# Attention kernel: second PSUM bank pair for the j = 1 output accumulators in the last image, later evacuation and row sums there, and plain layouts for the split weight and activation tiles

A Trainium2 kernel in Tile, reviewed for correctness before it was run.

## The reference

~~~python
import numpy as np
import jax
import jax.numpy as jnp
def _softmax(x, axis=-1):
    return jax.nn.softmax(x, axis=axis)
def _gelu(x):
    return jax.nn.gelu(x, approximate=True)
def _silu(x):
    return jax.nn.silu(x)
def _sigmoid(x):
    return jax.nn.sigmoid(x)
def _layernorm(x, axis=-1, eps=1e-5):
    m = jnp.mean(x, axis=axis, keepdims=True)
    v = jnp.var(x, axis=axis, keepdims=True)
    return (x - m) / jnp.sqrt(v + eps)
def _scatter_add(tgt, idx, src, axis=0):
    return tgt.at[idx].add(src)
def _segment_sum(src, seg, n):
    return jax.ops.segment_sum(src, seg, n)
kernel_name = 'mk_conv_seq_d1_conv_nhwc256_79adce'
def setup_inputs(seed: int = 0):
    np.random.seed(seed)
    _w = jnp.asarray
    def _rec_inputs():
        import jax
        import jax.numpy as jnp
        _gk = jax.random.key(seed)
        x = -0.0002928 + 1 * jax.random.normal(jax.random.fold_in(_gk, 1), (4, 64, 64, 256), jnp.float32)
        return x
    x = _rec_inputs()
    def _L0_conv_setup():
        import jax, jax.numpy as jnp
        import numpy as np
        key = jax.random.key(seed)
        ks = jax.random.split(key, 8)
        B, W, H, C = (4, 64, 64, 256)
        C2 = C // 2
        s = 0.05
        x = jax.random.normal(ks[0], (B, W, H, C), dtype=jnp.float32)
        Wq = jax.random.normal(ks[1], (C, C2), dtype=jnp.float32) * s
        bq = jax.random.normal(ks[2], (C2,), dtype=jnp.float32) * s
        Wk = jax.random.normal(ks[3], (C, C2), dtype=jnp.float32) * s
        bk = jax.random.normal(ks[4], (C2,), dtype=jnp.float32) * s
        Wv = jax.random.normal(ks[5], (C, C), dtype=jnp.float32) * s
        bv = jax.random.normal(ks[6], (C,), dtype=jnp.float32) * s
        gamma = jnp.array([0.5], dtype=jnp.float32)
        return {'x': x, 'Wq': Wq, 'bq': bq, 'Wk': Wk, 'bk': bk, 'Wv': Wv, 'bv': bv, 'gamma': gamma}
    _L0_conv_all = _L0_conv_setup()
    _L0_conv_in = {k: v for k, v in _L0_conv_all.items() if k in ('Wq', 'bq', 'Wk', 'bk', 'Wv', 'bv', 'gamma', )}
    del _L0_conv_all
    return {
        "x": x,
        "L0_conv_Wq": _L0_conv_in["Wq"],
        "L0_conv_bq": _L0_conv_in["bq"],
        "L0_conv_Wk": _L0_conv_in["Wk"],
        "L0_conv_bk": _L0_conv_in["bk"],
        "L0_conv_Wv": _L0_conv_in["Wv"],
        "L0_conv_bv": _L0_conv_in["bv"],
        "L0_conv_gamma": _L0_conv_in["gamma"],
    }
def reference(x, L0_conv_Wq, L0_conv_bq, L0_conv_Wk, L0_conv_bk, L0_conv_Wv, L0_conv_bv, L0_conv_gamma):
    import jax
    import jax.numpy as jnp
    def _L0_conv_ref(x, Wq, bq, Wk, bk, Wv, bv, gamma):
        import jax, jax.numpy as jnp
        import numpy as np
        B, W, H, C = x.shape
        N = W * H
        q = jnp.einsum('bwhc,cd->bwhd', x, Wq) + bq
        k = jnp.einsum('bwhc,cd->bwhd', x, Wk) + bk
        v = jnp.einsum('bwhc,cd->bwhd', x, Wv) + bv
        pq = q.reshape(B, -1, N)
        pk = k.reshape(B, -1, N)
        pv = v.reshape(B, -1, N)
        energy = jnp.einsum('bcn,bcm->bnm', pq, pk)
        attention = jax.nn.softmax(energy, axis=-1)
        out = jnp.einsum('bcm,bnm->bcn', pv, attention)
        out = out.reshape(B, W, H, C)
        return gamma * out + x
    def _gn(v, G=32, eps=1e-5):
        B_, H_, W_, C_ = v.shape
        g = v.reshape(B_, H_, W_, G, C_ // G)
        m = jnp.mean(g, axis=(1, 2, 4), keepdims=True)
        s = jnp.var(g, axis=(1, 2, 4), keepdims=True)
        return ((g - m) / jnp.sqrt(s + eps)).reshape(v.shape)
    def _ln_c(v, eps=1e-6):
        m = jnp.mean(v, axis=-1, keepdims=True)
        s = jnp.var(v, axis=-1, keepdims=True)
        return (v - m) / jnp.sqrt(s + eps)
    def _ln_t(v, eps=1e-5):
        m = jnp.mean(v, axis=-1, keepdims=True)
        s = jnp.var(v, axis=-1, keepdims=True)
        return (v - m) / jnp.sqrt(s + eps)
    def _to_tokens(v):
        B_, H_, W_, C_ = v.shape
        return v.reshape(B_, H_ * W_, C_)
    def _from_tokens(t, like):
        return t.reshape(like.shape)
    x = _L0_conv_ref(x, L0_conv_Wq, L0_conv_bq, L0_conv_Wk, L0_conv_bk, L0_conv_Wv, L0_conv_bv, L0_conv_gamma)
    return x
~~~

## The kernel before

This version passed the check below.

~~~python
from contextlib import ExitStack
from itertools import cycle
import concourse.bass as bass
import concourse.tile as tile
from concourse import mybir
from concourse.masks import make_identity
from concourse._compat import with_exitstack
F32 = mybir.dt.float32
F32R = mybir.dt.float32r
I32 = mybir.dt.int32
AF = mybir.ActivationFunctionType
ALU = mybir.AluOpType
AX = mybir.AxisListType
PSUM = bass.MemoryType.PSUM
DRAM = bass.MemoryType.DRAM
@with_exitstack
def kernel_body(
    ctx: ExitStack,
    tc: tile.TileContext,
    x: bass.AP,
    wq: bass.AP,
    bq: bass.AP,
    wk: bass.AP,
    bk: bass.AP,
    wv: bass.AP,
    bv: bass.AP,
    gamma: bass.AP,
    out: bass.AP,
):
    nc = tc.nc
    B, W, H, C = x.shape
    P = 128
    N = W * H
    C2 = C // 2
    NM = N // P
    KC = C // P
    NI = NM // 2
    Z_LOW, Z_HIGH = 2.0**-60, 2.0**80
    assert (C, C2, N, KC) == (256, P, 4096, 2)
    def columns(t, nb):
        return t.rearrange("b w h c -> b (w h c)").rearrange(
            "b (a s g f) -> b g a s f", a=P, s=2, f=nb
        )
    XB = 256
    xv = columns(x, XB)
    const = ctx.enter_context(tc.tile_pool(name="const", bufs=1))
    E = 2.0**-12
    UPPER = 1.0 - 2.0**-13
    REST = 1.0 / (1.0 + E)
    NB = 512
    NJ = NB // P
    NG = N // NB
    NU = NM // 2
    STEPS = NG * NU
    LOOK = 2
    xg, og = columns(x, NB), columns(out, NB)
    ident = const.tile([P, P], F32, name="ident")
    ones_r = const.tile([P, P], F32R, name="ones")
    ones = ones_r.bitcast(F32)
    again = const.tile([P, 1], I32, name="again")
    gam3 = const.tile([P, 3], F32, name="gam")
    gam, gam1, gam2 = (gam3[:, i : i + 1] for i in range(3))
    zs = const.tile([P, 1], F32, name="zs")
    rall = const.tile([P, B * NG, NJ], F32, name="rall")
    bias = const.tile([P, 2 * C2], F32, name="bias")
    bvs = const.tile([P, KC], F32, name="bvs")
    with ExitStack() as fast:
        fast.enter_context(tc.manual_schedule())
        pool = lambda name, bufs, **kw: fast.enter_context(
            tc.tile_pool(name=name, bufs=bufs, **kw)
        )
        qkv = pool("qkv", 1)
        ppool = pool("ppool", 2)
        work = pool("work", 2)
        kpool = pool("kpool", 3)
        dram = pool("dram", 2, space=DRAM)
        ps_e = pool("ps_e", 2, space=PSUM)
        ps_p = pool("ps_p", 1, space=PSUM)
        ps_o = pool("ps_o", 1, space=PSUM)
        vall = qkv.tile([P, NU, 3, 2, C], F32R, tag="v", name="v")
        wfs = qkv.tile([P, 6 * KC * C + 32], F32R, tag="wf", name="wf")
        wf = [
            wfs[:, o : o + 3 * KC * C].rearrange("p (f k c) -> p f k c", f=3, k=KC)
            for o in (3 * KC * C + 32, 0)
        ]
        zd, rd = (dram.tile([B * NG, NB], F32, tag=n, name=n, bufs=1) for n in ("zd", "rd"))
        xs4 = work.tile([P, 4, 2, XB], F32, tag="o", name="xs", bufs=1)
        raw = ppool.tile([P, 2, KC, C], F32, tag="x", name="raw")
        scaled = ppool.tile([P, 2, KC, C], F32, tag="x", name="scaled")
        nc.sync.dma_start(xs4[:, 0], xv[0, 0])
        nc.scalar.dma_start(raw[:, 0, :, :C2], wq.rearrange("(k p) d -> p k d", p=P))
        nc.scalar.dma_start(raw[:, 0, :, C2:], wk.rearrange("(k p) d -> p k d", p=P))
        nc.sync.dma_start(raw[:, 1], wv.rearrange("(k p) e -> p k e", p=P))
        nc.gpsimd.memset(zs, 1.0)
        nc.gpsimd.dma_start(bias[:, :C2], bq.partition_broadcast(P))
        nc.gpsimd.dma_start(bias[:, C2:], bk.partition_broadcast(P))
        make_identity(nc, ident)
        nc.vector.tensor_scalar(ones_r, zs.to_broadcast([P, P]), 1.0, None, ALU.mult)
        nc.scalar.activation(zs, zs, AF.Exp)
        wp = ps_e.tile([P, P], F32, tag="e", name="wp")
        for _ in range(6):
            nc.tensor.matmul(wp, ones, ones, start=True, stop=True)
        for eh in range(KC):
            nc.gpsimd.dma_start(bvs[:, eh : eh + 1], bv[eh * P : (eh + 1) * P].unsqueeze(1))
        nc.gpsimd.dma_start(gam, gamma.partition_broadcast(P))
        nc.gpsimd.tensor_scalar(bvs, bvs, REST / E, None, ALU.mult)
        nc.gpsimd.tensor_scalar(gam1, gam, 1.0 + E, None, ALU.mult)
        nc.gpsimd.tensor_scalar(gam2, gam1, 1.0 + E, None, ALU.mult)
        qd, kf, vf, units, loads, now = {}, {}, {}, {}, {}, {}
        active, stores = [], []
        def proceed():
            for pieces in list(active):
                if next(pieces, StopIteration) is StopIteration:
                    active.remove(pieces)
        def split(h, l, d, y, scale=E):
            nc.scalar.activation(h, y, AF.Identity, scale=UPPER * scale)
            yield
            for t, f in ((d, 1.0 / scale + 1.0), (l, 1.0 / scale)):
                nc.vector.scalar_tensor_tensor(t, h.bitcast(F32), -f, y, ALU.mult, ALU.add)
                yield
        def weights(w):
            nc.scalar.mul(scaled[:, w], raw[:, w], E ** -(w + 1))
            yield from split(*(wf[w][:, f] for f in range(3)), scaled[:, w])
        XF = 6 * C + 16
        def image(b):
            for g in range(NG):
                qd[b, g] = dram.tile([P, NJ, 3, P], F32R, tag=f"qd{g}", name=f"qd_{b}_{g}")
            for t in range(NU):
                kf[b, t] = dram.tile([P, 2, 3, P], F32R, tag=f"kf{t}", name=f"kf_{b}_{t}")
                vf[b, t] = dram.tile([P, 3, 2, C], F32R, tag=f"vf{t}", name=f"vf_{b}_{t}")
        def bank(name, shape, b, ring):
            if b:
                tile_ = spare(name, shape)
                now["turn"] += 1
                return tile_
            pool, tag = next(rings[ring])
            return pool.tile(shape, F32, tag=tag, name=name)
        def spare(name, shape):
            pool, tag = now["banks"][now["turn"] % len(now["banks"])]
            return pool.tile(shape, F32, tag=tag, name=name)
        def load_x(b, i):
            if i >= NI:
                return
            if b == 0:
                t = xs4[:, i % 4]
            else:
                t = work.tile([P, 2, XB], F32, tag="xin", name=f"x_{b}_{i}", bufs=1)
            if b or i:
                nc.sync.dma_start(t, xv[b, i])
            loads["x", b, i] = t
        def transposed(b, i):
            xs = loads.pop(("x", b, i))
            tp = units["xt", b, i] = bank(f"xt_{b}_{i}", [P, KC, 2, P], b, 0)
            for k in range(KC):
                for s in range(2):
                    nc.tensor.transpose(tp[:, k, s, :], xs[:, s, k * P : (k + 1) * P], ident)
        def x_forms(b, i):
            y = units.pop(("xt", b, i))
            if b == 0:
                f = ppool.tile([P, XF], F32R, tag="ld", name=f"xf_{b}_{i}")
            else:
                f = work.tile([P, XF], F32R, tag="xf", name=f"xf_{b}_{i}", bufs=1)
            f = f[:, 16 : 16 + 6 * C].rearrange("p (f k s a) -> p f k s a", f=3, k=KC, s=2)
            units["xf", b, i] = f
            h = f[:, 0]
            nc.scalar.activation(h, y, AF.Identity, scale=UPPER)
            yield
            nc.vector.scalar_tensor_tensor(f[:, 2], h.bitcast(F32), 1.0 + E, y, ALU.mult, ALU.subtract)
            yield
            nc.vector.tensor_tensor(f[:, 1], y, h.bitcast(F32), ALU.subtract)
            yield
        def products(b, i, w, fs):
            xf = units["xf", b, i]
            if fs[0] == 2:
                units[w, b, i] = bank(f"qv{w}_{b}_{i}", [P, 2, C], b, 1)
            to = units[w, b, i]
            for f in fs:
                for s in range(2):
                    for k in range(KC):
                        if w:
                            left, right = wf[1][:, f, k, s * P : (s + 1) * P], xf[:, f, k]
                        else:
                            left, right = xf[:, f, k, s, :], wf[0][:, f, k]
                        nc.tensor.matmul(
                            to[:, s, :],
                            left,
                            right.rearrange("p s a -> p (s a)") if w else right,
                            start=(f == 2 and s == k == 0),
                            stop=(f == 1 and k == KC - 1),
                            skip_group_check=True,
                        )
        def biased(i):
            to = units[0, 0, i]
            for f in range(2):
                for s in range(2):
                    nc.tensor.matmul(
                        to[:, s, :], ones_r, bf[:, f, :], start=False, stop=False,
                        skip_group_check=True,
                    )
        def seed_qk(b, i):
            y = units[0, b, i]
            if b == 0:
                nc.scalar.activation(y, y, AF.Identity, scale=REST)
                return
            nc.vector.scalar_tensor_tensor(
                y, y, REST, bias.unsqueeze(1).to_broadcast([P, 2, C]), ALU.mult, ALU.add
            )
        def seed_v(b, i):
            y = units[1, b, i]
            for eh in range(KC):
                nc.scalar.activation(
                    y[:, eh, :], y[:, eh, :], AF.Identity, bias=bvs[:, eh : eh + 1], scale=REST
                )
        def qk_forms(b, i):
            y = units.pop((0, b, i))
            f = work.tile([P, 2, 3, C], F32R, tag="pf", name=f"f_{b}_{i}")
            h = f[:, :, 0, :]
            nc.scalar.activation(h, y, AF.Identity, scale=UPPER / 64)
            yield
            for j, s, op in ((1, -64.0, ALU.add), (2, 64.0 * (1.0 + E), ALU.subtract)):
                nc.vector.scalar_tensor_tensor(f[:, :, j, :], h.bitcast(F32), s, y, ALU.mult, op)
                yield
            for s in range(2):
                stores.append((kf[b, i // 2 + NU // 2 * s][:, i % 2], f[:, s, :, C2:]))
                stores.append((qd[b, i // NJ + NG // 2 * s][:, i % NJ], f[:, s, :, :C2]))
        def v_forms(b, i):
            y = units.pop((1, b, i))
            units.pop(("xf", b, i))
            if b == 0:
                f = vall[:, i]
            else:
                f = work.tile([P, 3, 2, C], F32R, tag="pf", name=f"vf_{b}_{i}")
            yield from split(f[:, 0], f[:, 1], f[:, 2], y)
            if b:
                stores.append((vf[b, i], f))
        def store():
            for to, f in stores:
                nc.gpsimd.dma_start(to, f)
            stores.clear()
        def load_v(b, t):
            nc.gpsimd.dma_start(vall[:, t], vf[b, t])
        def load_q(b, g):
            t = work.tile([P, NJ, 3, P], F32R, tag="q", name=f"q_{b}_{g}")
            nc.gpsimd.dma_start(t, qd[b, g])
            loads["q", b, g] = t
        def load_k(n):
            b, u = divmod(n, STEPS)
            if b < B:
                t = kpool.tile([P, 2, 3, P], F32R, tag="k", name=f"k_{b}_{u}")
                nc.gpsimd.dma_start(t, kf[b, u % NU])
                loads["k", n] = t
        def forms(n, i, f):
            b, u = divmod(n, STEPS)
            return loads["k", n][:, i, f, :], loads["q", b, u // NU][:, :, f, :]
        def cross(n):
            if n >= B * STEPS:
                return
            for i in range(2):
                e = units["e", n, i] = ps_e.tile([P, NB], F32, tag="e", name=f"e_{n}_{i}")
                nc.tensor.matmul(e, *forms(n, i, 2), start=True, stop=False, skip_group_check=True)
                nc.scalar.mul(e, e, -REST)
        def energy(n):
            if n >= B * STEPS:
                return
            if n % NU:
                x = ppool.tile([P, 2, NB], F32, tag="x", name=f"x_{n}")
            else:
                x = ppool.tile([P, 2, NB], F32, tag="s", name=f"s_{n // NU}")
            units[n] = x
            for i in range(2):
                e = units.pop(("e", n, i))
                for f in range(2):
                    nc.tensor.matmul(
                        e, *forms(n, i, f), start=False, stop=(f == 1), skip_group_check=True
                    )
                nc.scalar.activation(x[:, i, :], e, AF.Exp, scale=(1.0 + E) ** 3 / E)
        def upper(n):
            if n >= B * STEPS:
                return
            h = ppool.tile([P, 2, NB], F32R, tag="h", name=f"h_{n}", bufs=3)
            nc.scalar.activation(h, units[n], AF.Identity, scale=UPPER)
            units[n] = units[n], h
        def halves(n):
            if n >= B * STEPS:
                return
            x, h = units[n]
            if n % NU:
                s = now["s"]
                nc.vector.tensor_tensor(s, s, x, ALU.add)
            else:
                now["s"] = x
            ld = ppool.tile([P, 2, 2, NB], F32R, tag="ld", name=f"ld_{n}")
            l, d = ld[:, 0], ld[:, 1]
            nc.vector.tensor_tensor(l, x, h.bitcast(F32), ALU.subtract)
            nc.vector.scalar_tensor_tensor(
                d, h.bitcast(F32), 1.0 + E, x, ALU.mult, ALU.subtract
            )
            if n % NU == NU - 1:
                nc.vector.tensor_tensor(s[:, 0, :], s[:, 0, :], s[:, 1, :], ALU.add)
                now["sum"] = s
            units[n] = h, l, d
        def attend(n, j, order=(0, 1, 2)):
            t = n % NU
            if t == 0:
                for c in "ab":
                    now[c, j] = ps_o.tile([P, NB], F32, tag=f"{c}{j}", name=f"{c}{j}_{n // NU}")
            for f in order:
                to = now["ab"[f == 2], j]
                for i in range(2):
                    nc.tensor.matmul(
                        to,
                        vall[:, t, f, i, j * P : (j + 1) * P],
                        units[n][f][:, i, :],
                        start=(t == 0 and i == 0 and f != 1),
                        stop=(t == NU - 1 and i == 1 and f != 0),
                        skip_group_check=True,
                    )
        def emptied(n, j):
            if j == 0:
                now["o"] = work.tile([P, 2, 2, NB], F32, tag="o", name=f"o_{n // NU}", bufs=1)
            for c, scale in enumerate((gam2, gam1)):
                nc.scalar.activation(
                    now["o"][:, c, j, :], now["ab"[c], j], AF.Identity, scale=scale
                )
        def sum_forms(n):
            s = now["total"] = now["sum"]
            f = work.tile([P, 2, NB], F32R, tag="r", name=f"zf_{n // NU}", bufs=1)
            h, l = now["z"] = f[:, 0, :], f[:, 1, :]
            nc.scalar.activation(h, s[:, 0, :], AF.Identity, scale=UPPER)
            yield
            nc.vector.tensor_tensor(l, s[:, 0, :], h.bitcast(F32), ALU.subtract)
            yield
        def sums(n):
            zp = spare(f"z_{n // NU}", [P, NB])
            for f, x in enumerate(now["z"]):
                nc.tensor.matmul(zp, ones_r, x, start=(f == 0), stop=(f == 1))
            nc.scalar.copy(now["total"][0:1, 0, :], zp[0:1, :])
        def finish(n, o, s):
            b, g = divmod(n, NG)
            r4 = rall[:, n, :]
            row = lambda t: t[n : n + 1, :]
            spread = lambda t: row(t).rearrange("o (p j) -> (o p) j", j=NJ)
            nc.sync.dma_start(row(zd), s[0:1, 0, :])
            yield
            nc.sync.dma_start(r4, spread(zd))
            yield
            yield
            nc.vector.reciprocal(r4, r4)
            yield
            nc.sync.dma_start(spread(rd), r4)
            nc.vector.tensor_tensor(o[:, 0], o[:, 0], o[:, 1], ALU.add)
            yield
            r = work.tile([P, NB], F32, tag="r", name=f"r_{n}", bufs=1)
            nc.sync.dma_start(r, rd[n, :].partition_broadcast(P))
            yield
            yield
            nc.vector.tensor_tensor(
                o[:, 0], o[:, 0], r.unsqueeze(1).to_broadcast([P, 2, NB]), ALU.mult
            )
            yield
            nc.gpsimd.dma_start(o[:, 0], xg[b, g], accum_op=ALU.add)
            yield
            yield
            yield
            nc.sync.dma_start(og[b, g], o[:, 0])
        def inside(ok, r):
            nc.vector.tensor_scalar(ok, r, 1.0 / Z_HIGH, None, ALU.is_ge)
            nc.vector.scalar_tensor_tensor(ok, r, 1.0 / Z_LOW, ok, ALU.is_le, ALU.mult)
        def finish_last(n, xr):
            b, g = B - 1, NG - 1
            attend(n, 0)
            zp = ps_e.tile([P, NJ], F32, tag="e", name="zp")
            for j in range(NJ):
                nc.tensor.matmul(
                    zp[:, j : j + 1], now["sum"][:, 0, j::NJ], ones[:, :1], start=True, stop=True
                )
            r4 = rall[:, B * NG - 1, :]
            nc.vector.reciprocal(r4, zp)
            work_ = ppool.tile([P, 2, NB], F32, tag="x", name="last")
            spread, ok = work_[:, 0].rearrange("p (q j) -> p q j", j=NJ), work_[:, 1, : B * NG * NJ]
            nc.vector.tensor_tensor(
                spread,
                ident.unsqueeze(2).to_broadcast([P, P, NJ]),
                r4.unsqueeze(1).to_broadcast([P, P, NJ]),
                ALU.mult,
            )
            inside(ok, rall.rearrange("p n j -> p (n j)"))
            nc.vector.tensor_reduce(zs, ok, AX.X, ALU.min)
            emptied(n, 0)
            o = now["o"]
            attend(n, 1, (2,))
            rp = ps_e.tile([P, NB], F32, tag="e", name="rp")
            nc.tensor.matmul(rp, ones, work_[:, 0], start=True, stop=True)
            attend(n, 1, (0, 1))
            np_ = ps_p.tile([P, 1], F32, tag="p0", name="np")
            nc.tensor.matmul(np_, ones, zs, start=True, stop=True)
            nc.scalar.activation(o[:, 1, 1, :], now["b", 1], AF.Identity, scale=gam1)
            r = work.tile([P, NB], F32, tag="r", name="r_last", bufs=1)
            nc.scalar.copy(r, rp)
            nc.vector.tensor_tensor(o[:, 0, 0, :], o[:, 0, 0, :], o[:, 1, 0, :], ALU.add)
            nc.vector.tensor_tensor(o[:, 0, 0, :], o[:, 0, 0, :], r, ALU.mult)
            nc.vector.tensor_tensor(xr[:, 0, :], xr[:, 0, :], o[:, 0, 0, :], ALU.add)
            nc.sync.dma_start(og[b, g][:, 0], xr[:, 0, :])
            nc.vector.tensor_tensor(o[:, 1, 1, :], o[:, 1, 1, :], r, ALU.mult)
            nc.vector.tensor_tensor(xr[:, 1, :], xr[:, 1, :], o[:, 1, 1, :], ALU.add)
            nc.vector.scalar_tensor_tensor(o[:, 0, 1, :], now["a", 1], gam2, r, ALU.mult, ALU.mult)
            nc.vector.tensor_tensor(xr[:, 1, :], xr[:, 1, :], o[:, 0, 1, :], ALU.add)
            nc.sync.dma_start(og[b, g][:, 1], xr[:, 1, :])
            nc.vector.tensor_scalar(again, np_, P - 0.5, None, ALU.is_lt)
        R = STEPS // NI
        def step(n, engine):
            b, u = divmod(n, STEPS)
            i, r = divmod(u, R)
            b += 1
            made = now["made"]
            if engine == "pe" and b < B:
                if r == 0:
                    transposed(b, i)
                elif r == 3:
                    products(b, i, 0, (2,))
                elif r == 4:
                    products(b, i, 0, (0, 1))
                elif r == 5:
                    products(b, i, 1, (2,))
                elif r == 6:
                    products(b, i, 1, (0, 1))
            elif engine == "act" and b < B:
                if r == 1:
                    made["x"] = x_forms(b, i)
                    next(made["x"])
                    load_x(b, i + 1)
                elif r == 5:
                    made["qk"] = qk_forms(b, i)
                    next(made["qk"])
                elif r == 6:
                    seed_v(b, i)
                elif r == 7:
                    made["v"] = v_forms(b, i)
                    next(made["v"])
            elif engine == "dve":
                if r == 0 and "v" in made:
                    for _ in made.pop("v"):
                        pass
                if b < B:
                    if r in (1, 2):
                        next(made["x"])
                    elif r == 3:
                        seed_qk(b, i)
                    elif r == 5:
                        next(made["qk"])
                    elif r == 6:
                        for _ in made.pop("qk"):
                            pass
                    elif r == 7:
                        next(made["v"])
        now["made"] = {}
        now["turn"], now["banks"] = 0, [(ps_p, "p0"), (ps_p, "p1")]
        rings = cycle(now["banks"]), cycle([(ps_o, tag) for tag in ("a0", "a1", "b0", "b1")])
        image(0)
        for i in range(4):
            load_x(0, i)
        bf = work.tile([P, XF], F32R, tag="xf", name="bf", bufs=1)
        bf = bf[:, : 2 * C].rearrange("p (f c) -> p f c", f=2)
        transposed(0, 0)
        first = [weights(0), x_forms(0, 0), weights(1)]
        for pieces in first + first:
            next(pieces)
        nc.scalar.activation(bf[:, 0], bias, AF.Identity, scale=UPPER / P)
        for pieces in first:
            next(pieces)
        nc.vector.scalar_tensor_tensor(
            bf[:, 1], bias, 1.0 / P, bf[:, 0].bitcast(F32), ALU.mult, ALU.subtract
        )
        nc.gpsimd.tensor_scalar(bias, bias, REST, None, ALU.mult)
        products(0, 0, 0, (2,))
        products(0, 0, 1, (2,))
        biased(0)
        seed_qk(0, 0)
        seed_v(0, 0)
        transposed(0, 1)
        for _ in x_forms(0, 1):
            pass
        for i in range(NI):
            products(0, i, 0, (0, 1))
            qk = qk_forms(0, i)
            next(qk)
            products(0, i, 1, (0, 1))
            vs = v_forms(0, i)
            next(vs)
            xs = iter(())
            if i + 2 < NI:
                transposed(0, i + 2)
                xs = x_forms(0, i + 2)
                next(xs)
            if i + 1 < NI:
                products(0, i + 1, 0, (2,))
                biased(i + 1)
                seed_qk(0, i + 1)
                products(0, i + 1, 1, (2,))
                seed_v(0, i + 1)
            load_x(0, i + 4)
            for pieces in (qk, vs, xs):
                for _ in pieces:
                    pass
            store()
            if i in (7, 10):
                cross(i // 9)
            elif i in (8, 11):
                energy(i // 9)
            elif i in (9, 12):
                upper(i // 10)
            elif i == 14:
                halves(0)
            if i == 4:
                load_q(0, 0)
            if i in (4, 5, 6):
                load_k(i - 4)
            elif i in (8, 11):
                load_k(3 + i // 9)
        for n in range(B * STEPS):
            b, u = divmod(n, STEPS)
            g, t = divmod(u, NU)
            final = n == B * STEPS - 1
            if n == 0:
                image(1)
                load_x(1, 0)
            if u == STEPS - 5 and b + 2 < B:
                image(b + 2)
                load_x(b + 2, 0)
            if n == B * STEPS - 6:
                xr = ppool.tile([P, 2, NB], F32, tag="s", name="xr")
                nc.sync.dma_start(xr, xg[b, g])
            cross(n + LOOK)
            turn = t == NU - 1 and not final
            if t == 0 and n:
                upper(n + LOOK - 1)
            if turn:
                zf = sum_forms(n)
                next(zf)
            p = n if n < 8 else 2 * n - 8 if n < 12 else n + 4
            step(p, "act")
            if not final:
                attend(n, 0)
            energy(n + LOOK)
            load_k(n + LOOK + 3)
            store()
            if t == 0 and n:
                emptied(n - 1, 1)
            if turn:
                emptied(n, 0)
            else:
                upper(n + LOOK)
            step(p, "pe")
            if t == 0 and n:
                sums(n - 1)
                active.append(finish(n // NU - 1, now["o"], now["total"]))
            halves(n + 1)
            if turn:
                next(zf)
            step(p, "dve")
            if final:
                finish_last(n, xr)
                break
            attend(n, 1)
            if 8 <= n < 12:
                for engine in ("act", "pe", "dve"):
                    step(p + 1, engine)
            if t == 6 and n + NU < B * STEPS:
                load_q(*divmod(n // NU + 1, NG))
            if n >= STEPS - NU + 3 and (n - 3) // NU % NG == NG - 1 and (n - 3) // STEPS + 1 < B:
                load_v((n - 3) // STEPS + 1, (n - 3) % NU)
            proceed()
    NB = 512
    NG = N // NB
    NJ = NB // P
    NP = NM // 2
    with tc.If(nc.values_load(again[0:1, 0:1]) > 0), ExitStack() as general:
        pool = lambda name, bufs, **kw: general.enter_context(
            tc.tile_pool(name=name, bufs=bufs, **kw)
        )
        xpool, xtpool, qkv = pool("gx", 2), pool("gxt", 2), pool("gqkv", 1)
        ppool, work = pool("gp", NP + 2), pool("gw", 1)
        wqk_sb = qkv.tile([P, KC, 2 * C2], F32, tag="wqk", name="wqk_sb")
        nc.sync.dma_start(wqk_sb[:, :, :C2], wq.rearrange("(k p) d -> p k d", p=P))
        nc.sync.dma_start(wqk_sb[:, :, C2:], wk.rearrange("(k p) d -> p k d", p=P))
        wv_sb = qkv.tile([P, KC, C], F32, tag="wv", name="wv_sb")
        nc.sync.dma_start(wv_sb, wv.rearrange("(k p) e -> p k e", p=P))
        bqk_sb = qkv.tile([P, 2 * C2], F32, tag="bqk", name="bqk_sb")
        nc.gpsimd.dma_start(bqk_sb[:, :C2], bq.partition_broadcast(P))
        nc.gpsimd.dma_start(bqk_sb[:, C2:], bk.partition_broadcast(P))
        bv_sb = qkv.tile([P, KC], F32, tag="bv", name="bv_sb")
        for eh in range(KC):
            nc.gpsimd.dma_start(bv_sb[:, eh : eh + 1], bv[eh * P : (eh + 1) * P].unsqueeze(1))
        ps_s = pool("gs", 2, space=PSUM)
        ps_t = pool("gt", 2, space=PSUM)
        ps_o = pool("go", 1, space=PSUM)
        class Projection:
            def __init__(self, b, xpool, psum, xt_out, qk_out, v_out):
                self.b, self.xpool, self.psum = b, xpool, psum
                self.xt_out, self.qk_out, self.v_out = xt_out, qk_out, v_out
                self.xs, self.xt = {}, {}
            def load(self, g):
                if g < NI and g not in self.xs:
                    self.xs[g] = self.xpool.tile([P, 2, XB], F32, tag="x", name=f"x_{self.b}_{g}")
                    nc.sync.dma_start(self.xs[g], xv[self.b, g])
            def transposed(self, i):
                for g in range(i, i + 2):
                    self.load(g)
                pool, tag = self.psum()
                tp = pool.tile([P, KC, 2, P], F32, tag=tag, name=f"xt_{self.b}_{i}")
                for k in range(KC):
                    for s in range(2):
                        nc.tensor.transpose(
                            tp[:, k, s, :],
                            self.xs[i][:, s, k * P : (k + 1) * P],
                            ident,
                        )
                self.xt[i] = self.xt_out(i)
                nc.scalar.copy(self.xt[i], tp)
            def qk(self, i):
                pool, tag = self.psum()
                qk = pool.tile([P, 2, 2 * C2], F32, tag=tag, name=f"qk_{self.b}_{i}")
                for s in range(2):
                    for k in range(KC):
                        nc.tensor.matmul(
                            qk[:, s, :],
                            self.xt[i][:, k, s, :],
                            wqk_sb[:, k, :],
                            start=(k == 0),
                            stop=(k == KC - 1),
                        )
                for dst, o in self.qk_out(i):
                    w = dst.shape[2]
                    nc.vector.tensor_tensor(
                        dst,
                        qk[:, :, o : o + w],
                        bqk_sb[:, o : o + w].unsqueeze(1).to_broadcast([P, 2, w]),
                        ALU.add,
                    )
            def v(self, i):
                pool, tag = self.psum()
                vp = pool.tile([P, KC, C], F32, tag=tag, name=f"v_{self.b}_{i}")
                for eh in range(KC):
                    for k in range(KC):
                        nc.tensor.matmul(
                            vp[:, eh, :],
                            wv_sb[:, k, eh * P : (eh + 1) * P],
                            self.xt[i][:, k].rearrange("p s a -> p (s a)"),
                            start=(k == 0),
                            stop=(k == KC - 1),
                        )
                to, bias, scale = self.v_out(i)
                for eh in range(KC):
                    nc.scalar.activation(
                        to[:, eh, :],
                        vp[:, eh, :],
                        AF.Identity,
                        bias=bias[:, eh : eh + 1],
                        scale=scale,
                    )
        for b in range(B):
            pvT = qkv.tile([P, NM, C], F32, tag="pvT", name=f"gpvT_{b}")
            pq = qkv.tile([P, NM, P], F32, tag="pq", name=f"gpq_{b}")
            pk = qkv.tile([P, NM, P], F32, tag="pk", name=f"gpk_{b}")
            pqf = pq.rearrange("p j d -> p (j d)")
            pr = Projection(
                b,
                xpool,
                lambda: (ps_t, "t"),
                lambda i: xtpool.tile([P, KC, 2, P], F32, tag="xt", name=f"gxt_{b}_{i}"),
                lambda i: ((pq[:, i::NI, :], 0), (pk[:, i::NI, :], C2)),
                lambda i: (pvT[:, 2 * i : 2 * i + 2, :], bv_sb, 1.0),
            )
            for i in range(NI):
                pr.transposed(i)
                pr.qk(i)
                pr.v(i)
            for g in range(NG):
                ps = []
                mx = work.tile([P, 2, NB], F32, tag="mx", name=f"gmx_{b}_{g}")
                for t in range(NP):
                    sp = ps_s.tile([P, 2, NB], F32, tag="s", name=f"gs_{b}_{g}_{t}")
                    for h in range(2):
                        nc.tensor.matmul(
                            sp[:, h, :],
                            pk[:, 2 * t + h, :],
                            pqf[:, g * NB : (g + 1) * NB],
                            start=True,
                            stop=True,
                        )
                    p = ppool.tile([P, 2, NB], F32, tag="p", name=f"gp_{b}_{g}_{t}")
                    nc.scalar.copy(p, sp)
                    ps.append(p)
                    nc.vector.tensor_tensor(mx, mx if t else p, p, ALU.max)
                m1 = work.tile([P, NB], F32, tag="m1", name=f"gm1_{b}_{g}")
                nc.vector.tensor_tensor(m1, mx[:, 0, :], mx[:, 1, :], ALU.max)
                tp = ps_t.tile([P, NJ, P], F32, tag="t", name=f"gmt_{b}_{g}")
                for j in range(NJ):
                    nc.tensor.transpose(tp[:, j, :], m1[:, j * P : (j + 1) * P], ident)
                cm = work.tile([P, NJ], F32, tag="cm", name=f"gcm_{b}_{g}")
                nc.vector.tensor_reduce(cm, tp, AX.X, ALU.max)
                diag = work.tile([P, NJ, P], F32, tag="diag", name=f"gdiag_{b}_{g}")
                nc.vector.tensor_tensor(
                    diag,
                    ident.unsqueeze(1).to_broadcast([P, NJ, P]),
                    cm.unsqueeze(2).to_broadcast([P, NJ, P]),
                    ALU.mult,
                )
                sb = ps_t.tile([P, NB], F32, tag="t", name=f"gsb_{b}_{g}")
                nc.tensor.matmul(
                    sb, ones, diag.rearrange("p j n -> p (j n)"), start=True, stop=True
                )
                shift = work.tile([P, NB], F32, tag="shift", name=f"gshift_{b}_{g}")
                nc.vector.tensor_copy(shift, sb)
                ssum = work.tile([P, 2, NB], F32, tag="ssum", name=f"gssum_{b}_{g}")
                acc = [
                    ps_o.tile([P, NB], F32, tag=f"o{s}", name=f"go{s}_{b}_{g}")
                    for s in range(2)
                ]
                for t, p in enumerate(ps):
                    nc.vector.tensor_tensor(
                        p, p, shift.unsqueeze(1).to_broadcast([P, 2, NB]), ALU.subtract
                    )
                    nc.scalar.activation(p, p, AF.Exp)
                    if t == 0:
                        nc.vector.tensor_copy(ssum, p)
                    else:
                        nc.vector.tensor_tensor(ssum, ssum, p, ALU.add)
                    for h in range(2):
                        for s in range(2):
                            nc.tensor.matmul(
                                acc[s],
                                pvT[:, 2 * t + h, s * P : (s + 1) * P],
                                p[:, h, :],
                                start=(t == h == 0),
                                stop=(2 * t + h == NM - 1),
                            )
                xr = xpool.tile([P, 2, NB], F32, tag="xr", name=f"gxr_{b}_{g}")
                nc.sync.dma_start(xr, xg[b, g])
                nc.vector.tensor_tensor(ssum[:, 0, :], ssum[:, 0, :], ssum[:, 1, :], ALU.add)
                zb = ps_t.tile([P, NB], F32, tag="t", name=f"gzb_{b}_{g}")
                nc.tensor.matmul(zb, ones, ssum[:, 0, :], start=True, stop=True)
                r = work.tile([P, NB], F32, tag="r", name=f"gr_{b}_{g}")
                nc.vector.reciprocal(r, zb)
                for s in range(2):
                    y = work.tile([P, NB], F32, tag="y", name=f"gy_{b}_{g}_{s}")
                    nc.vector.scalar_tensor_tensor(y, r, gam, acc[s], ALU.mult, ALU.mult)
                    nc.vector.tensor_tensor(xr[:, s, :], xr[:, s, :], y, ALU.add)
                nc.sync.dma_start(og[b, g], xr)
_INS = [
    "x", "L0_conv_Wq", "L0_conv_bq", "L0_conv_Wk", "L0_conv_bk",
    "L0_conv_Wv", "L0_conv_bv", "L0_conv_gamma",
]
_OUT = (4, 64, 64, 256)
def kernel(**inputs):
    import numpy as _np
    import concourse.bacc as _bacc
    from concourse.bass_utils import run_bass_kernel_spmd as _run
    nc = _bacc.Bacc("TRN2", target_bir_lowering=False, num_devices=1)
    arrays, args = {}, []
    for name in _INS:
        a = _np.ascontiguousarray(inputs[name])
        arrays[f"in_{name}_dram"] = a
        args.append(
            nc.dram_tensor(
                f"in_{name}_dram", a.shape, mybir.dt.from_np(a.dtype), kind="ExternalInput"
            ).ap()
        )
    args.append(nc.dram_tensor("out_0_dram", _OUT, F32, kind="ExternalOutput").ap())
    with tile.TileContext(nc) as tc:
        kernel_body(tc, *args)
    r = _run(nc, [arrays], core_ids=[0])
    return r.results[0]["out_0_dram"]
~~~

## The change

In the last image no projection work remains, so PSUM tags `p0` and `p1` are free. The change alternates the j = 1 output accumulators between that pair and `a1`/`b1` from one query group to the next. The evacuation and the row-sum matmuls of a finished group can then move one step later, so the tensor engine need not wait at a group change. The padded flat weight and activation buffers also become plain five-dimensional tiles.

~~~diff
--- before.py
+++ after.py
@@ -77,13 +77,9 @@
         ps_e = pool("ps_e", 2, space=PSUM)
         ps_p = pool("ps_p", 1, space=PSUM)
         ps_o = pool("ps_o", 1, space=PSUM)
         vall = qkv.tile([P, NU, 3, 2, C], F32R, tag="v", name="v")
-        wfs = qkv.tile([P, 6 * KC * C + 32], F32R, tag="wf", name="wf")
-        wf = [
-            wfs[:, o : o + 3 * KC * C].rearrange("p (f k c) -> p f k c", f=3, k=KC)
-            for o in (3 * KC * C + 32, 0)
-        ]
+        wf = qkv.tile([P, 2, 3, KC, C], F32R, tag="wf", name="wf")
         zd, rd = (dram.tile([B * NG, NB], F32, tag=n, name=n, bufs=1) for n in ("zd", "rd"))
         xs4 = work.tile([P, 4, 2, XB], F32, tag="o", name="xs", bufs=1)
         raw = ppool.tile([P, 2, KC, C], F32, tag="x", name="raw")
         scaled = ppool.tile([P, 2, KC, C], F32, tag="x", name="scaled")
@@ -119,10 +115,9 @@
                 nc.vector.scalar_tensor_tensor(t, h.bitcast(F32), -f, y, ALU.mult, ALU.add)
                 yield
         def weights(w):
             nc.scalar.mul(scaled[:, w], raw[:, w], E ** -(w + 1))
-            yield from split(*(wf[w][:, f] for f in range(3)), scaled[:, w])
-        XF = 6 * C + 16
+            yield from split(*(wf[:, w, f] for f in range(3)), scaled[:, w])
         def image(b):
             for g in range(NG):
                 qd[b, g] = dram.tile([P, NJ, 3, P], F32R, tag=f"qd{g}", name=f"qd_{b}_{g}")
             for t in range(NU):
@@ -156,12 +151,11 @@
                     nc.tensor.transpose(tp[:, k, s, :], xs[:, s, k * P : (k + 1) * P], ident)
         def x_forms(b, i):
             y = units.pop(("xt", b, i))
             if b == 0:
-                f = ppool.tile([P, XF], F32R, tag="ld", name=f"xf_{b}_{i}")
+                f = ppool.tile([P, 3, KC, 2, P], F32R, tag="ld", name=f"xf_{b}_{i}")
             else:
-                f = work.tile([P, XF], F32R, tag="xf", name=f"xf_{b}_{i}", bufs=1)
-            f = f[:, 16 : 16 + 6 * C].rearrange("p (f k s a) -> p f k s a", f=3, k=KC, s=2)
+                f = work.tile([P, 3, KC, 2, P], F32R, tag="xf", name=f"xf_{b}_{i}", bufs=1)
             units["xf", b, i] = f
             h = f[:, 0]
             nc.scalar.activation(h, y, AF.Identity, scale=UPPER)
             yield
@@ -177,11 +171,11 @@
             for f in fs:
                 for s in range(2):
                     for k in range(KC):
                         if w:
-                            left, right = wf[1][:, f, k, s * P : (s + 1) * P], xf[:, f, k]
+                            left, right = wf[:, 1, f, k, s * P : (s + 1) * P], xf[:, f, k]
                         else:
-                            left, right = xf[:, f, k, s, :], wf[0][:, f, k]
+                            left, right = xf[:, f, k, s, :], wf[:, 0, f, k]
                         nc.tensor.matmul(
                             to[:, s, :],
                             left,
                             right.rearrange("p s a -> p (s a)") if w else right,
@@ -301,10 +295,13 @@
             units[n] = h, l, d
         def attend(n, j, order=(0, 1, 2)):
             t = n % NU
             if t == 0:
-                for c in "ab":
-                    now[c, j] = ps_o.tile([P, NB], F32, tag=f"{c}{j}", name=f"{c}{j}_{n // NU}")
+                for i, c in enumerate("ab"):
+                    pool, tag = ps_o, f"{c}{j}"
+                    if j and n >= (B - 1) * STEPS and n // NU % 2 == 0:
+                        pool, tag = now["banks"][i]
+                    now[c, j] = pool.tile([P, NB], F32, tag=tag, name=f"{c}{j}_{n // NU}")
             for f in order:
                 to = now["ab"[f == 2], j]
                 for i in range(2):
                     nc.tensor.matmul(
@@ -330,9 +327,13 @@
             yield
             nc.vector.tensor_tensor(l, s[:, 0, :], h.bitcast(F32), ALU.subtract)
             yield
         def sums(n):
-            zp = spare(f"z_{n // NU}", [P, NB])
+            if n < (B - 1) * STEPS:
+                zp = spare(f"z_{n // NU}", [P, NB])
+            else:
+                pool, tag = (ps_o, "b1") if n // NU % 2 else now["banks"][1]
+                zp = pool.tile([P, NB], F32, tag=tag, name=f"z_{n // NU}")
             for f, x in enumerate(now["z"]):
                 nc.tensor.matmul(zp, ones_r, x, start=(f == 0), stop=(f == 1))
             nc.scalar.copy(now["total"][0:1, 0, :], zp[0:1, :])
         def finish(n, o, s):
@@ -458,10 +459,10 @@
         rings = cycle(now["banks"]), cycle([(ps_o, tag) for tag in ("a0", "a1", "b0", "b1")])
         image(0)
         for i in range(4):
             load_x(0, i)
-        bf = work.tile([P, XF], F32R, tag="xf", name="bf", bufs=1)
-        bf = bf[:, : 2 * C].rearrange("p (f c) -> p f c", f=2)
+        bf = work.tile([P, 3, KC, 2, P], F32R, tag="xf", name="bf", bufs=1)
+        bf = bf[:, 0].rearrange("p k s a -> p k (s a)")
         transposed(0, 0)
         first = [weights(0), x_forms(0, 0), weights(1)]
         for pieces in first + first:
             next(pieces)
@@ -543,17 +544,18 @@
                 attend(n, 0)
             energy(n + LOOK)
             load_k(n + LOOK + 3)
             store()
-            if t == 0 and n:
-                emptied(n - 1, 1)
+            late = n >= (B - 1) * STEPS
+            if t == late and n > 1:
+                emptied(n - 1 - late, 1)
             if turn:
                 emptied(n, 0)
             else:
                 upper(n + LOOK)
             step(p, "pe")
-            if t == 0 and n:
-                sums(n - 1)
+            if t == late and n > 1:
+                sums(n - 1 - late)
                 active.append(finish(n // NU - 1, now["o"], now["total"]))
             halves(n + 1)
             if turn:
                 next(zf)
~~~

## The check

The check is the build for the chip, then a run in the instruction-level simulator with its race detector on. The run must end, and the outputs must be finite and agree with the reference within bounds. The ways it can end:

A. it passes
B. a data race: two accesses to the same memory (SBUF, PSUM or DRAM) that nothing orders, a PSUM bank conflict among them
C. a semaphore race: a wait that different increments can meet, or an increment or clear that is not ordered with a wait and can change what the wait sees
D. deadlock or hang: instructions wait on each other for ever, whether the build finds the cycle, the simulator stops, or the run times out
E. NaN or inf turns up in an output or on the way
F. wrong values: finite, but they differ from the reference by more than the check allows
G. a read of memory that was never written or still holds another tile's data, or an access out of bounds
H. the build refuses the kernel: no space, an operand or instruction that the hardware rules do not allow, or a check of the builder such as low-precision accumulation
I. the chip stops the program with an error

## The review, before the run

Constants: B = 4, STEPS = 128, NU = 16, NG = 8. The last image is n = 384..511, groups 24..31. PSUM has `e` twice, `p0`, `p1`, `a0`, `a1`, `b0`, `b1`: eight banks, one slot per tag outside `e`.

**Layouts.**
- `wf` holds 2·3·2·256 = 3072 elements per partition, 32 fewer than before. `wf[:, w, f]` is [P, KC, C], matching `scaled[:, w]`. Safe.
- `xf` holds 1536 elements and fits the 2048-element `ld` slot. `bf[:, 0]` becomes [P, 2, 256], as `biased` expects. Safe.
- `n > 1` with t == 0 selects the same steps as the old `n` test before the last image. Safe.

**p0/p1 handover at n = 384.** `step` runs with p = n + 4, so image 3's projections end at n = 379. The last `v` pieces drain at p = 384, which is n = 380. At n = 384, `attend(384, 1)` can take `p0` for a and `p1` for b, since 24 is even. Safe.

**Row sums at the boundary.** At n = 384, late is True and t is 0, so nothing is emptied. At n = 385, t == late holds and the code calls `sums(n - 1 - late)`, which is `sums(383)`. The test `if n < (B - 1) * STEPS` sees 383 < 384 and takes `spare(...)`.

`spare` picks from `now["banks"]`, only `p0` or `p1`. Three projected images advance `turn` by 48 each, to 144, so the choice is `p0`. The other parity would be equally bad.

`p0` holds group 24's a accumulator, first written at n = 384. Its remaining matmuls are in `attend(385, 1)` through `attend(399, 1)`: 15 steps of four. The pool has `bufs=1`, so the z tile of group 23 cannot get its slot until those matmuls finish. They follow `sums(383)` on the tensor engine, and `fast.enter_context(tc.manual_schedule())` asks for the written order. The sums matmul waits for a release that depends on matmuls behind it in its own queue. That is a cycle over a slot, which the build detects.

Group 23's accumulators are in `a1`/`b1`, so `b1` would have been the consistent choice. The branch tests the finished group's step, while `late` tests the current step. They disagree only for group 23.

**Evacuation reads the wrong tile.** `emptied` reads `now["ab"[c], j]`. With the later call, `attend(n, 1)` at t = 0 has already rebound `now["a", 1]` and `now["b", 1]`. At n = 385, `emptied(383, 1)` therefore copies group 24's partial sums, covering 256 of 4096 keys. Group 23's finished j = 1 accumulators are never read.

The same happens at every later boundary, so groups 23..30 lose their j = 1 half: one eighth of the output. The values are finite and plainly wrong. This would fail the comparison if the kernel were built.

**Later groups' slots.** `sums(399)` uses `p1` after group 24's last matmul, while group 25 is on `a1`/`b1`. `sums(415)` uses `b1` while group 26 is on `p0`/`p1`. No cycle. `np_` takes `p0` in group 31, an odd group on `a1`/`b1`; safe.

**finish timing.** It now starts at t = 1 and stores at the twelfth call, t = 12, before `o` is rewritten at t = 15. The `r` tag alternates zf and r in order, and `xr` gets group 30's `s` slot in time. Safe.

**Races and numerics.** Accesses go through tracked tiles, so same-bank pairs are ordered. Reading an open accumulation after a synchronised matmul is legal on the hardware, and `cross` already does it in this kernel, with `skip_group_check=True` on the matmul as in `attend`. The split arithmetic is unchanged.

Least trust: `sums(383)` at n = 385, requesting `p0` while it is a live accumulator. The stale `now` lookup in `emptied` comes second and shows only if the build succeeds.

Chances: A 1%, B 2%, C 1%, D 76%, E 1%, F 13%, G 3%, H 3%, I 0%.

Forecast: D

## The result

The version deadlocked.

~~~text
DeadlockException: Deadlock detected!
Tile z_23_17184 (needed by I-17185, InstMatmult from kernel.py::337) is waiting for a slot of tag 'p0' of pool 'ps_p' (bufs=1); all of that tag's slots are held by a1_24_17150.
Tile ld_387_17224 (needed by I-17225, InstTensorTensor from kernel.py::288) is waiting for a slot of tag 'ld' of pool 'ppool' (bufs=2); all of that tag's slots are held by ld_385_17147, ld_386_17189.
Tile k_3_7_17219 (needed by I-17220, InstDMACopy from kernel.py::244) is waiting for a slot of tag 'k' of pool 'kpool' (bufs=3); all of that tag's slots are held by k_3_4_17103, k_3_5_17142, k_3_6_17178.
If the tiles on a line above must be live at the same time, raise bufs= for their tag or give some of them another tag.
  line 772, in kernel: with tile.TileContext(nc) as tc:
~~~

## The repair

A later version passed the same check. Against the failing version:

~~~diff
--- before.py
+++ after.py
@@ -312,12 +312,15 @@
                         stop=(t == NU - 1 and i == 1 and f != 0),
                         skip_group_check=True,
                     )
-        def emptied(n, j):
+        def emptied(n, j, banks=None):
             if j == 0:
                 now["o"] = work.tile([P, 2, 2, NB], F32, tag="o", name=f"o_{n // NU}", bufs=1)
             for c, scale in enumerate((gam2, gam1)):
                 nc.scalar.activation(
-                    now["o"][:, c, j, :], now["ab"[c], j], AF.Identity, scale=scale
+                    now["o"][:, c, j, :],
+                    banks[c] if banks else now["ab"[c], j],
+                    AF.Identity,
+                    scale=scale,
                 )
         def sum_forms(n):
             s = now["total"] = now["sum"]
@@ -328,7 +331,7 @@
             nc.vector.tensor_tensor(l, s[:, 0, :], h.bitcast(F32), ALU.subtract)
             yield
         def sums(n):
-            if n < (B - 1) * STEPS:
+            if n + NU < (B - 1) * STEPS:
                 zp = spare(f"z_{n // NU}", [P, NB])
             else:
                 pool, tag = (ps_o, "b1") if n // NU % 2 else now["banks"][1]
@@ -546,8 +549,10 @@
             load_k(n + LOOK + 3)
             store()
             late = n >= (B - 1) * STEPS
+            if t == 0 and n:
+                done = full
             if t == late and n > 1:
-                emptied(n - 1 - late, 1)
+                emptied(n - 1 - late, 1, done)
             if turn:
                 emptied(n, 0)
             else:
@@ -564,6 +569,7 @@
                 finish_last(n, xr)
                 break
             attend(n, 1)
+            full = now["a", 1], now["b", 1]
             if 8 <= n < 12:
                 for engine in ("act", "pe", "dve"):
                     step(p + 1, engine)
~~~

## Which parts matter

Each of these was run through the same check:

- only the part of the repair at lines 315 to 315 (from `def emptied(n, j):`) of the failing version: deadlocked, as before
- only the part of the repair at lines 331 to 331 (from `if n < (B - 1) * STEPS:`) of the failing version: gave wrong values ("output 0 (4, 64, 64, 256): relative error 8.746e+01 (under 2e-2 is asked for); farthest at (3, 28, 50, 128): -39870.5859375 for 2.612565517425537")
- only the part of the repair at lines 567 to 567 (from `if 8 <= n < 12:`) of the failing version: deadlocked, as before
- the repair without its part at lines 320 to 320 (from `now["o"][:, c, j, :], now["ab"[c], j], AF.Identity, scale=scale`) of the failing version: gave wrong values ("output 0 (4, 64, 64, 256): relative error 8.746e+01 (under 2e-2 is asked for); farthest at (3, 28, 50, 128): -39870.5859375 for 2.612565517425537")
- the repair without its part at lines 331 to 331 (from `if n < (B - 1) * STEPS:`) of the failing version: deadlocked, as before
- the repair without its part at lines 549 to 550 (from `if t == late and n > 1:`) of the failing version: gave wrong values ("output 0 (4, 64, 64, 256): relative error 8.746e+01 (under 2e-2 is asked for); farthest at (3, 28, 50, 128): -39870.5859375 for 2.612565517425537")

## Why

The fault is the bank choice in `sums`: `if n < (B - 1) * STEPS:` followed by `zp = spare(f"z_{n // NU}", [P, NB])`. With B = 4 and STEPS = 128 the bound is 384. The argument is the last step of the finished group, whereas `late = n >= (B - 1) * STEPS` tests the step now running. The two tests disagree for one group only, the last of the third image.

In code order:

1. At n = 384, `attend(384, 1)` opens group 24. Since 24 is even, `pool, tag = now["banks"][i]` puts its a accumulator, named a1_24, in `p0` and its b accumulator in `p1`. This is the holder, and it comes first.
2. No output accumulator is evacuated at n = 384, because t is 0 and `late` is True.
3. At n = 385, `sums(n - 1 - late)` is `sums(383)`. Because 383 < 384, it calls `spare`. The turn counter has advanced 3 × 16 per projected image over three images, to 144, so the choice is `p0`. The tile is z_23, as 383 // 16 = 23. This is the waiter, and it comes second.
4. Later still come `attend(385, 1)` to `attend(399, 1)`, which keep accumulating into a1_24.

The tag has one slot. z_23's first matmul needs a1_24 released, and that release needs the matmuls of item 4. Under `tc.manual_schedule()` those stand behind z_23's matmul on the tensor engine. That is the cycle, and the first line of the message names its two tiles.

The other two lines follow from it. ld_387 is first written by `halves(387)` at n = 386. One of its two slots is held by ld_385, which `attend(385, 1)` still has to read. k_3_7 is loaded at n = 386 as `load_k(391)`. Its slots include that of k_3_4 (step 388), whose matmuls in `cross(388)` and `energy(388)` come at n = 386, also behind z_23.

The repair line `if n + NU < (B - 1) * STEPS:` removes the deadlock. It changes one call: 383 + 16 = 399 fails the test, while 367 + 16 = 383 still passes it. z_23 then takes `b1`, since 23 is odd. Group 23's own b accumulator held that slot, and its accesses all precede `sums(383)`. This is a cure of the cycle. The line on its own ended the deadlock, all three message lines included, and the repair without it deadlocked as before.

That run then gave wrong values, which is a second fault in the same change. `emptied` reads `now["ab"[c], j]`, but one step later `attend(n, 1)` has already bound the next group's accumulators there. The other repair lines cure this. `full` is set after each `attend(n, 1)`, `done` copies it at t = 0 before the rebinding, and `banks[c]` reads it. Leaving out either the read, or the saving and passing of `done`, gave the same error. The reported element (3, 28, 50, 128) decodes through `columns` to image 3, g = 1, s = 1, which is in the j = 1 half of group 25.

The new layouts of `wf`, `xf` and `bf` are untouched by the repair and have no part in either fault. The message does not list which accesses keep a1_24 alive; that comes from the code. The repair without only its `full = ...` line was not run.

## On a chip

The build stops, so nothing reaches a chip. Issued in the written order it would hang there too, because the tensor engine would wait at z_23's matmul for later matmuls of its own, and the Trainium skill's page "TensorE: Matmul & The Clock Gate" says matmuls start and end in program order. The stale read in `emptied` would give wrong output with no error; that rests on the code and the simulator runs, as no chip run is shown.

## The review in hindsight

The review was right, and the deciding step was to substitute the boundary value: "The test `if n < (B - 1) * STEPS` sees 383 < 384 and takes `spare(...)`." It then counted the turn to 144, named `p0`, found group 24's a accumulator in it, and listed the 15 later steps of matmuls that keep it alive. The tool message names the same tag and the same two tiles.

It also found the second fault, that `emptied` reads rebound accumulators. It put this after the deadlock because the build would stop first. The run with only the `sums` line repaired confirms that order.

The `ld` and `k` waits in the message were not predicted, but they follow from the same blocked matmul. No step of the review that bears on the result was wrong.

## What to carry to other kernels

When a change delays the consumer of a finished group by a step, evaluate every condition at the first delayed call. One test may use the finished group's index and another the current step, and they can disagree for exactly one group. For each single-slot tag, list the holder's remaining accesses and check that none stands behind the waiter on the same in-order engine. Check also every name looked up at the later time, since a dictionary entry may by then refer to the next group's tile: here curing the deadlock alone exposed wrong values.
